# Late-stage rework: output totals opened early in two shared PSUM banks, with late embeddings added there by the vector engine

A Trainium2 kernel in raw Bass, reviewed for correctness before it was run.

## The reference

~~~python
import numpy as np
import jax
import jax.numpy as jnp
def _softmax(x, axis=-1):
    return jax.nn.softmax(x, axis=axis)
def _gelu(x):
    return jax.nn.gelu(x, approximate=True)
def _silu(x):
    return jax.nn.silu(x)
def _sigmoid(x):
    return jax.nn.sigmoid(x)
def _layernorm(x, axis=-1, eps=1e-05):
    m = jnp.mean(x, axis=axis, keepdims=True)
    v = jnp.var(x, axis=axis, keepdims=True)
    return (x - m) / jnp.sqrt(v + eps)
def _scatter_add(tgt, idx, src, axis=0):
    return tgt.at[idx].add(src)
def _segment_sum(src, seg, n):
    return jax.ops.segment_sum(src, seg, n)
kernel_name = 'mk_rec_standalone_d1_rec_r8_31b990'
def setup_inputs(seed: int=0):
    np.random.seed(seed)
    _w = jnp.asarray
    def _rec_inputs():
        import jax
        import jax.numpy as jnp
        _rk = jax.random.key(seed)
        r_numerical = 8.7408e-05 + 1.0001 * jax.random.normal(jax.random.fold_in(_rk, 1), (512, 13), jnp.float32)
        r_cat_features = jnp.stack([jax.random.randint(jax.random.fold_in(jax.random.fold_in(_rk, 2), 0), (512,), 2, 6250, jnp.int32), jax.random.randint(jax.random.fold_in(jax.random.fold_in(_rk, 2), 1), (512,), 0, 49998, jnp.int32), jax.random.randint(jax.random.fold_in(jax.random.fold_in(_rk, 2), 2), (512,), 0, 49999, jnp.int32), jax.random.randint(jax.random.fold_in(jax.random.fold_in(_rk, 2), 3), (512,), 0, 6250, jnp.int32), jax.random.randint(jax.random.fold_in(jax.random.fold_in(_rk, 2), 4), (512,), 0, 49999, jnp.int32), jax.random.randint(jax.random.fold_in(jax.random.fold_in(_rk, 2), 5), (512,), 0, 6250, jnp.int32), jax.random.randint(jax.random.fold_in(jax.random.fold_in(_rk, 2), 6), (512,), 0, 6250, jnp.int32), jax.random.randint(jax.random.fold_in(jax.random.fold_in(_rk, 2), 7), (512,), 1, 49998, jnp.int32), jax.random.randint(jax.random.fold_in(jax.random.fold_in(_rk, 2), 8), (512,), 0, 49991, jnp.int32), jax.random.randint(jax.random.fold_in(jax.random.fold_in(_rk, 2), 9), (512,), 0, 49998, jnp.int32), jax.random.randint(jax.random.fold_in(jax.random.fold_in(_rk, 2), 10), (512,), 2, 49999, jnp.int32), jax.random.randint(jax.random.fold_in(jax.random.fold_in(_rk, 2), 11), (512,), 1, 49998, jnp.int32), jax.random.randint(jax.random.fold_in(jax.random.fold_in(_rk, 2), 12), (512,), 0, 6250, jnp.int32), jax.random.randint(jax.random.fold_in(jax.random.fold_in(_rk, 2), 13), (512,), 2, 49998, jnp.int32), jax.random.randint(jax.random.fold_in(jax.random.fold_in(_rk, 2), 14), (512,), 1, 6250, jnp.int32), jax.random.randint(jax.random.fold_in(jax.random.fold_in(_rk, 2), 15), (512,), 0, 49998, jnp.int32), jax.random.randint(jax.random.fold_in(jax.random.fold_in(_rk, 2), 16), (512,), 0, 6250, jnp.int32), jax.random.randint(jax.random.fold_in(jax.random.fold_in(_rk, 2), 17), (512,), 0, 49997, jnp.int32), jax.random.randint(jax.random.fold_in(jax.random.fold_in(_rk, 2), 18), (512,), 1, 6250, jnp.int32), jax.random.randint(jax.random.fold_in(jax.random.fold_in(_rk, 2), 19), (512,), 1, 49996, jnp.int32), jax.random.randint(jax.random.fold_in(jax.random.fold_in(_rk, 2), 20), (512,), 0, 6250, jnp.int32), jax.random.randint(jax.random.fold_in(jax.random.fold_in(_rk, 2), 21), (512,), 2, 49998, jnp.int32), jax.random.randint(jax.random.fold_in(jax.random.fold_in(_rk, 2), 22), (512,), 0, 6250, jnp.int32), jax.random.randint(jax.random.fold_in(jax.random.fold_in(_rk, 2), 23), (512,), 0, 6250, jnp.int32), jax.random.randint(jax.random.fold_in(jax.random.fold_in(_rk, 2), 24), (512,), 2, 6250, jnp.int32), jax.random.randint(jax.random.fold_in(jax.random.fold_in(_rk, 2), 25), (512,), 0, 49999, jnp.int32)], axis=0)
        return (r_numerical, r_cat_features)
    r_numerical, r_cat_features = _rec_inputs()
    def _L0_rec_setup():
        import jax, jax.numpy as jnp
        import numpy as np
        B, T, V, D, NN = (4096, 26, 6250, 128, 13)
        HID = [256, 128, 1]
        def _glorot(key, shape):
            fan_in, fan_out = (shape[0], shape[1])
            std = np.sqrt(2.0 / (fan_in + fan_out))
            return jax.random.normal(key, shape, jnp.float32) * std
        key = jax.random.key(seed)
        ks = jax.random.split(key, 12)
        inp = {}
        inp['numerical'] = jax.random.normal(ks[0], (B, NN), jnp.float32)
        inp['cat_features'] = jax.random.randint(ks[1], (T, B), 0, V, dtype=jnp.int32)
        inp['tables'] = jax.random.normal(ks[2], (T, V, D), jnp.float32) * 0.01
        inp['w_wide'] = _glorot(ks[3], (NN, 1))
        inp['b_wide'] = jax.random.normal(ks[4], (1,), jnp.float32) * np.sqrt(1.0)
        din = NN + T * D
        inp['W1'] = _glorot(ks[5], (din, HID[0]))
        inp['b1'] = jax.random.normal(ks[6], (HID[0],), jnp.float32) * np.sqrt(1.0 / HID[0])
        inp['W2'] = _glorot(ks[7], (HID[0], HID[1]))
        inp['b2'] = jax.random.normal(ks[8], (HID[1],), jnp.float32) * np.sqrt(1.0 / HID[1])
        inp['W3'] = _glorot(ks[9], (HID[1], HID[2]))
        inp['b3'] = jax.random.normal(ks[10], (HID[2],), jnp.float32) * np.sqrt(1.0 / HID[2])
        return inp
    _L0_rec_all = _L0_rec_setup()
    _L0_rec_in = {k: v for k, v in _L0_rec_all.items() if k in ('tables', 'w_wide', 'b_wide', 'W1', 'b1', 'W2', 'b2', 'W3', 'b3')}
    del _L0_rec_all
    return {'r_numerical': r_numerical, 'r_cat_features': r_cat_features, 'L0_rec_tables': _L0_rec_in['tables'], 'L0_rec_w_wide': _L0_rec_in['w_wide'], 'L0_rec_b_wide': _L0_rec_in['b_wide'], 'L0_rec_W1': _L0_rec_in['W1'], 'L0_rec_b1': _L0_rec_in['b1'], 'L0_rec_W2': _L0_rec_in['W2'], 'L0_rec_b2': _L0_rec_in['b2'], 'L0_rec_W3': _L0_rec_in['W3'], 'L0_rec_b3': _L0_rec_in['b3']}
def reference(r_numerical, r_cat_features, L0_rec_tables, L0_rec_w_wide, L0_rec_b_wide, L0_rec_W1, L0_rec_b1, L0_rec_W2, L0_rec_b2, L0_rec_W3, L0_rec_b3):
    import jax
    import jax.numpy as jnp
    def _L0_rec_ref(numerical, cat_features, tables, w_wide, b_wide, W1, b1, W2, b2, W3, b3):
        import jax, jax.numpy as jnp
        import numpy as np
        B, T, V, D, NN = (4096, 26, 6250, 128, 13)
        HID = [256, 128, 1]
        def _glorot(key, shape):
            fan_in, fan_out = (shape[0], shape[1])
            std = np.sqrt(2.0 / (fan_in + fan_out))
            return jax.random.normal(key, shape, jnp.float32) * std
        emb = jax.vmap(lambda tab, idx: tab[idx])(tables, cat_features)
        emb_btd = jnp.transpose(emb, (1, 0, 2))
        wide_num = jax.nn.relu(numerical @ w_wide + b_wide)
        cat_sum = jnp.sum(emb_btd, axis=1)
        linear_output = cat_sum + wide_num
        x = jnp.concatenate([numerical, emb_btd.reshape(numerical.shape[0], T * D)], axis=1)
        x = jax.nn.relu(x @ W1 + b1)
        x = jax.nn.relu(x @ W2 + b2)
        dnn_output = x @ W3 + b3
        return jax.nn.sigmoid(dnn_output + linear_output)
    y = _L0_rec_ref(r_numerical, r_cat_features, L0_rec_tables, L0_rec_w_wide, L0_rec_b_wide, L0_rec_W1, L0_rec_b1, L0_rec_W2, L0_rec_b2, L0_rec_W3, L0_rec_b3)
    return y
_drawn_inputs = setup_inputs
def setup_inputs(seed=0):
    import zlib
    import numpy as np
    out = dict(_drawn_inputs(seed))
    spreads = {}
    factors = {'L0_rec_b1': 3.356, 'L0_rec_b2': 3.5}
    for name, (base, spread) in spreads.items():
        noise = np.random.default_rng([zlib.crc32(name.encode()), seed]).standard_normal(out[name].shape)
        drawn = base * np.exp(spread * noise) if base else spread * noise
        out[name] = jnp.asarray(drawn.astype(out[name].dtype))
    for name, factor in factors.items():
        out[name] = (out[name] * factor).astype(out[name].dtype)
    return out
~~~

## The kernel before

This version passed the check below.

~~~python
from contextlib import ExitStack
import concourse.bass as bass
from concourse import mybir
F32 = mybir.dt.float32
I32 = mybir.dt.int32
U8 = mybir.dt.uint8
ALU = mybir.AluOpType
ACT = mybir.ActivationFunctionType
P = 128
LATE_TABLES = (23, 24)
LATE = len(LATE_TABLES)
SLOTS = 6
BY_SYNC = [(0, 2), (0, 3)]
BY_SCALAR = [(0, 1)]
REGS = 32
ROWS_A_STEP = 4
PICK_TABLE = 12
PICK_RING = 6
PICK_PIECE = 4
W1_CUTS = [0, 2, 8, 17, 26]
def build(nc, num, cat, tables, w_wide, b_wide, W1, b1, W2, b2, W3, b3, out):
    B, NUM = num.shape
    T, V, D = tables.shape
    H1, H2 = W2.shape
    CH = B // P
    KH = H1 // P
    K0 = NUM + 1
    BODY = T - LATE
    TILES = LATE * CH
    ROW = D * 4
    PER = V // P
    REST = V - PER * P
    BLOCKS = PER + 1
    HALF = CH // 2
    HW = HALF * P
    PIECES = PER // PICK_PIECE + 1
    assert 0 < REST <= P and PER % PICK_PIECE == 0
    assert LATE == 2 and B == CH * P and D == P and H2 == P and KH == 2 and T * CH <= P and W1_CUTS[-1] == T
    assert all(t == 0 for t, c in BY_SYNC + BY_SCALAR)
    OTHERS = [t for t in range(1, T) if t not in LATE_TABLES and t != PICK_TABLE]
    PARTS = [(t, q) for t in OTHERS[:-4] for q in range(2)] + [(0, 0)]
    PARTS += [(t, q) for t in OTHERS[-4:-1] for q in range(2)] + [(0, 1)]
    PARTS += [(t, q) for t in OTHERS[-1:] for q in range(2)]
    LAST = len(PARTS)
    assert HALF == 2 and LAST == (BODY - 1) * 2 and PARTS[0][1] == 0 and PARTS[1][1] == 1
    PICK_PARTS = (2, LAST - 8)
    PICK_END = LAST - 7
    def tiles(i):
        t, q = PARTS[i]
        return [(t, q + 2 * j) for j in range(HALF)]
    def blocks(i):
        lo, hi = PICK_PARTS
        return range((i - lo) * BLOCKS // (hi - lo), (i + 1 - lo) * BLOCKS // (hi - lo)) if lo <= i < hi else range(0)
    def rows_apart(t, c):
        return (t, c) in BY_SYNC + BY_SCALAR
    BODY_TILES = [(0, 0)] + [tile for i in range(LAST) for tile in tiles(i) if tile != (0, 0) and not rows_apart(*tile)]
    assert BODY_TILES[1] == (1, 0)
    def part_of(t, c):
        return PARTS.index((t, c % 2))
    def by_pool(i):
        return sum(not rows_apart(t, c) for t, c in tiles(i))
    rows = tables.rearrange("t v d -> (t v) d")
    row_bytes = tables.bitcast(U8).rearrange("t v d -> t (v d)")
    ctx = ExitStack()
    with ctx:
        def sb(name, shape, dt=F32):
            return ctx.enter_context(nc.sbuf_tensor(name, shape, dt))
        def bank(name):
            return ctx.enter_context(nc.psum_tensor(name, [P, 512], F32))
        def sem(name):
            return ctx.enter_context(nc.semaphore(name))
        def chunk(c):
            return slice(c * P, (c + 1) * P)
        def late_turn(n):
            return turn[(LAST + n) % 2][:, 0:P]
        def first_half(k, q):
            return first_layer[k][q][:, 0:HW]
        def first_chunk(k, c):
            return first_layer[k][c % 2][:, chunk(c // 2)]
        def second_chunk(c):
            return first_layer[0][c % 2][:, HW + c // 2 * P:HW + (c // 2 + 1) * P]
        def total_of(c):
            return total[c % 2][:, 0:D]
        def by_halves(ap):
            return ap.rearrange("x (j q p) -> x q j p", j=HALF, q=2)
        def sum_chunk(c):
            return emb_sum[:, c % 2, chunk(c // 2)]
        first_cat = sb("first_cat", [P, 1], I32)
        next_cat = sb("next_cat", [P, 1], I32)
        next_lim = sb("next_lim", [P, 1])
        next_neg = sb("next_neg", [P, 1])
        next_sum = sb("next_sum", [P, 1])
        next_row = sb("next_row", [P, 1], I32)
        first_lim = sb("first_lim", [P, 1])
        first_neg = sb("first_neg", [P, 1])
        first_row = sb("first_row", [P, 1], I32)
        cat_sb = sb("cat_sb", [T * CH, P], I32)
        cat_lim = sb("cat_lim", [T * CH, P])
        cat_neg = sb("cat_neg", [T * CH, P])
        cat_row = sb("cat_row", [T * CH, P])
        cat_byte = sb("cat_byte", [T * CH, P], I32)
        base = sb("base", [P, T, CH], I32)
        row_idx = sb("row_idx", [P, T * CH], I32)
        ident = sb("ident", [P, P])
        w1 = sb("w1", [P, T, H1])
        w1_num = sb("w1_num", [NUM, H1])
        vec_rows = sb("vec_rows", [KH + 2, P])
        vec_cols = sb("vec_cols", [P, KH + 2])
        b1_col, b2_col, w3_col = vec_cols[:, 0:KH], vec_cols[:, KH:KH + 1], vec_cols[:, KH + 1:KH + 2]
        ones = sb("ones", [P, D])
        w3_wide = sb("w3_wide", [P, D])
        w_wide_sb = sb("w_wide_sb", [K0, 1])
        w2 = sb("w2", [P, KH, H2])
        b3_sb = sb("b3_sb", [P, 1])
        table_warm = sb("table_warm", [1, 1])
        num_sb = sb("num_sb", [P, CH, K0])
        num_t = sb("num_t", [K0, B])
        wide = sb("wide", [P, CH])
        emb = sb("emb", [P, T, CH, D])
        emb_t = sb("emb_t", [P, SLOTS, HW])
        emb_sum = sb("emb_sum", [P, 2, HW])
        late_t = sb("late_t", [P, TILES, P])
        h1 = sb("h1", [P, KH, B])
        h2 = sb("h2", [H2, B])
        y = sb("y", [P, CH, D])
        block_rows = sb("block_rows", [P, BLOCKS, D])
        pick_cat = sb("pick_cat", [P, B], I32)
        pick_lim = sb("pick_lim", [P, B])
        pick_neg = sb("pick_neg", [P, B])
        row_int = sb("row_int", [P, BLOCKS], I32)
        row_no = sb("row_no", [P, BLOCKS])
        hot = sb("hot", [P, PICK_RING, B])
        pick_t = sb("pick_t", [P, B])
        first_layer = [[bank(f"first_layer{k}_{q}") for q in range(2)] for k in range(KH)]
        turn = [bank(f"turn{i}") for i in range(2)]
        total = [bank(f"total{i}") for i in range(2)]
        idx_bank, num_bank = total
        pick_bank, pick_row = total
        wide_cols, vec_place = total[0][:, 0:CH], total[0][:, CH:CH + KH + 2]
        first_loaded = sem("first_loaded")
        next_loaded = sem("next_loaded")
        cat_loaded = sem("cat_loaded")
        num_loaded = sem("num_loaded")
        w1_num_loaded = sem("w1_num_loaded")
        small_loaded = sem("small_loaded")
        w1_loaded = [sem(f"w1_loaded{i}") for i in range(len(W1_CUTS) - 1)]
        ident_steps = sem("ident_steps")
        base_ready = sem("base_ready")
        ones_ready = sem("ones_ready")
        vecs_ready = sem("vecs_ready")
        w3_ready = sem("w3_ready")
        first_steps = sem("first_steps")
        next_steps = sem("next_steps")
        cat_steps = sem("cat_steps")
        index_turned = sem("index_turned")
        rows_ready = sem("rows_ready")
        bytes_ready = sem("bytes_ready")
        fetched = {tile: sem(f"fetched{tile[0]}_{tile[1]}") for tile in BY_SYNC + BY_SCALAR}
        pick_cat_loaded = sem("pick_cat_loaded")
        blocks_loaded = [sem(f"blocks_loaded{i}") for i in range(PIECES)]
        row_int_ready = sem("row_int_ready")
        row_no_ready = sem("row_no_ready")
        pick_steps = sem("pick_steps")
        hot_ready = sem("hot_ready")
        hot_used = sem("hot_used")
        pick_copied = sem("pick_copied")
        pick_added = sem("pick_added")
        num_turned = sem("num_turned")
        num_copied = sem("num_copied")
        wide_done = sem("wide_done")
        vecs_turned = sem("vecs_turned")
        wide_ready = sem("wide_ready")
        gathered = [sem(f"gathered{t}_{q}") for t, q in PARTS]
        turned = sem("turned")
        copied = sem("copied")
        added = sem("added")
        used = sem("used")
        late_gathered = [sem(f"late_gathered{n}") for n in range(TILES)]
        late_turned = sem("late_turned")
        late_copied = sem("late_copied")
        late_added = sem("late_added")
        h1_low_done = sem("h1_low_done")
        h1_high_done = sem("h1_high_done")
        h1_low_ready = sem("h1_low_ready")
        h1_high_ready = sem("h1_high_ready")
        h2_done = sem("h2_done")
        h2_ready = sem("h2_ready")
        final_done = sem("final_done")
        y_ready = sem("y_ready")
        stored = sem("stored")
        SMALL = 7
        def load_piece(eng, i):
            lo, hi = i * PICK_PIECE, (i + 1) * PICK_PIECE
            if hi <= PER:
                eng.dma_start(block_rows[:, lo:hi, :],
                              tables[PICK_TABLE, 0:PER * P, :].rearrange("(p j) d -> p j d", j=PER)[:, lo:hi, :]
                              ).then_inc(blocks_loaded[i], 16)
            else:
                eng.dma_start(block_rows[0:REST, PER, :], tables[PICK_TABLE, PER * P:V, :]).then_inc(blocks_loaded[i], 16)
        def load_places(eng, t, c, lo):
            regs = [eng.alloc_register(f"at{c}_{lo + i}") for i in range(REGS)]
            eng.load(regs, cat_byte[t * CH + c:t * CH + c + 1, lo:lo + REGS])
            return regs
        def fetch_row(eng, reg, t, c, b):
            at = eng.snap(reg, donate=True, min_val=0, max_val=(V - 1) * ROW)
            eng.dma_start(emb[b:b + 1, t, c, :].bitcast(U8), row_bytes[t:t + 1, bass.ds(at, ROW)]
                          ).then_inc(fetched[t, c], 16)
        block = ctx.enter_context(nc.Block(no_gpsimd_drain=True))
        @block.sync
        def _(sp):
            with nc.allow_non_contiguous_dma(reason="one index for each partition"):
                sp.dma_start(first_cat[:, :], cat[0:1, 0:P].rearrange("a p -> p a")).then_inc(first_loaded, 16)
                sp.dma_start(next_cat[:, :], cat[1:2, 0:P].rearrange("a p -> p a")).then_inc(next_loaded, 16)
            for i, loaded in enumerate(w1_loaded):
                lo, hi = W1_CUTS[i], W1_CUTS[i + 1]
                sp.dma_start(w1[:, lo:hi, :], W1[NUM + lo * D:NUM + hi * D, :].rearrange("(t d) n -> d t n", d=D)
                             ).then_inc(loaded, 16)
            sp.wait_ge(bytes_ready, 1)
            for t, c in BY_SYNC:
                for lo in range(0, P, REGS):
                    regs = load_places(sp, t, c, lo)
                    for i in range(REGS):
                        fetch_row(sp, regs[i], t, c, lo + i)
                    del regs
            for c in range(CH):
                sp.wait_ge(y_ready, c + 1)
                sp.dma_start(out[chunk(c), :], y[:, c, :]).then_inc(stored, 16)
            sp.wait_ge(stored, 16 * CH)
        @block.gpsimd
        def _(gp):
            nc.gpsimd.memset(ident[:, :], 0.0).then_inc(ident_steps, 1)
            gp.wait_ge(ident_steps, 1)
            nc.gpsimd.affine_select(out=ident[:, :], in_=ident[:, :], compare_op=ALU.not_equal, fill=1.0,
                                    base=0, pattern=[[-1, P]], channel_multiplier=1).then_inc(ident_steps, 1)
            nc.gpsimd.iota(base[:, :, :], pattern=[[V, T], [0, CH]], base=0,
                           channel_multiplier=0).then_inc(base_ready, 1)
            nc.gpsimd.iota(row_int[:, 0:PER], pattern=[[1, PER]], base=0, channel_multiplier=PER
                           ).then_inc(row_int_ready, 1)
            nc.gpsimd.iota(row_int[:, PER:BLOCKS], pattern=[[1, 1]], base=PER * P, channel_multiplier=1
                           ).then_inc(row_int_ready, 1)
            def gather(t, c, index, landed):
                nc.gpsimd.indirect_dma_start(emb[:, t, c, :], None, rows, bass.IndirectOffsetOnAxis(ap=index, axis=0)
                                             ).then_inc(landed, 16)
            def column(t, c):
                return row_idx[:, t * CH + c:t * CH + c + 1]
            gp.wait_ge(first_steps, 3)
            gather(0, 0, first_row[:, :], gathered[part_of(0, 0)])
            gp.wait_ge(next_steps, 4)
            gather(1, 0, next_row[:, :], gathered[part_of(1, 0)])
            gp.wait_ge(rows_ready, 1)
            for t, c in BODY_TILES[2:]:
                gather(t, c, column(t, c), gathered[part_of(t, c)])
            for n in range(TILES):
                c, g = divmod(n, LATE)
                gather(LATE_TABLES[g], c, column(LATE_TABLES[g], c), late_gathered[n])
        @block.tensor
        def _(pe):
            pe.wait_ge(ident_steps, 2)
            pe.wait_ge(cat_steps, 3)
            nc.tensor.transpose(idx_bank[:, 0:T * CH], cat_row[:, :],
                                ident[0:T * CH, 0:T * CH]).then_inc(index_turned, 1)
            pe.wait_ge(num_loaded, 16)
            pe.wait_ge(ones_ready, 1)
            for c in range(CH):
                mm = nc.tensor.transpose(num_bank[0:K0, chunk(c)], num_sb[:, c, :], ident[:, :])
            mm.then_inc(num_turned, 1)
            pe.wait_ge(num_copied, 1)
            pe.wait_ge(w1_num_loaded, 16)
            for q in range(2):
                cols = by_halves(num_t[0:NUM, :])[:, q, :, :]
                for k in range(KH):
                    nc.tensor.matmul(first_half(k, q), w1_num[:, chunk(k)], cols, start=True, stop=True)
            def turn_part(i):
                if by_pool(i):
                    pe.wait_ge(gathered[i], 16 * by_pool(i))
                if i >= 2:
                    pe.wait_ge(added, i - 1)
                for j, (t, c) in enumerate(tiles(i)):
                    if (t, c) in fetched:
                        pe.wait_ge(fetched[t, c], 16 * P)
                    mm = nc.tensor.transpose(turn[i % 2][:, chunk(j)], emb[:, t, c, :], ident[:, :])
                mm.then_inc(turned, 1)
            def wait_w1(t, seen=set()):
                part = max(i for i, lo in enumerate(W1_CUTS) if lo <= t)
                if part not in seen:
                    pe.wait_ge(w1_loaded[part], 16)
                    seen.add(part)
            def sum_part(i):
                t, q = PARTS[i]
                wait_w1(t)
                pe.wait_ge(copied, i + 1)
                for k in range(KH):
                    mm = nc.tensor.matmul(first_half(k, q), w1[:, t, chunk(k)], emb_t[:, i % SLOTS, :],
                                          start=False, stop=False, skip_group_check=True)
                mm.then_inc(used, 1)
            def pick_block(j):
                if j == 0:
                    pe.wait_ge(vecs_ready, 1)
                if j % PICK_PIECE == 0:
                    pe.wait_ge(blocks_loaded[j // PICK_PIECE], 16)
                pe.wait_ge(hot_ready, j + 1)
                n = P if j < PER else REST
                mm = nc.tensor.matmul(pick_bank[:, :], block_rows[0:n, j, :], hot[0:n, j % PICK_RING, :],
                                      start=(j == 0), stop=(j == PER))
                mm.then_inc(hot_used, 1)
            def sum_picked():
                pe.wait_ge(pick_copied, 1)
                wait_w1(PICK_TABLE)
                for q in range(2):
                    for k in range(KH):
                        nc.tensor.matmul(first_half(k, q), w1[:, PICK_TABLE, chunk(k)], by_halves(pick_t[:, :])[:, q, :, :],
                                         start=False, stop=False, skip_group_check=True)
            def small_products():
                pe.wait_ge(small_loaded, 16 * SMALL)
                for c in range(CH):
                    mm = nc.tensor.matmul(wide_cols[:, c:c + 1], num_t[:, chunk(c)], w_wide_sb[:, :],
                                          start=True, stop=True)
                mm.then_inc(wide_done, 1)
                nc.tensor.transpose(vec_place, vec_rows[:, :],
                                    ident[0:KH + 2, 0:KH + 2]).then_inc(vecs_turned, 1)
            turn_part(0)
            for i in range(LAST):
                if i + 1 < LAST:
                    turn_part(i + 1)
                for j in blocks(i):
                    pick_block(j)
                if i + 1 < LAST:
                    sum_part(i)
                if i == PICK_PARTS[0] - 1:
                    small_products()
                if i == PICK_END:
                    sum_picked()
            def turn_tile(n):
                c, g = divmod(n, LATE)
                pe.wait_ge(late_gathered[n], 16)
                if n < 2:
                    pe.wait_ge(added, LAST - 1 + n)
                else:
                    pe.wait_ge(late_added, n - 1)
                nc.tensor.transpose(late_turn(n), emb[:, LATE_TABLES[g], c, :], ident[:, :]
                                    ).then_inc(late_turned, 1)
            def sum_tile(n):
                c, g = divmod(n, LATE)
                pe.wait_ge(late_copied, n + 1)
                if c >= 2:
                    pe.wait_ge(h2_ready, c - 1)
                for k, done in enumerate([h1_low_done, h1_high_done]):
                    mm = nc.tensor.matmul(first_chunk(k, c), w1[:, LATE_TABLES[g], chunk(k)], late_t[:, n, :],
                                          start=False, stop=False, skip_group_check=True)
                    if g == LATE - 1:
                        mm.then_inc(done, 1)
            def begin_total(c):
                pe.wait_ge(late_added, (c + 1) * LATE)
                if c >= 2:
                    pe.wait_ge(y_ready, c - 1)
                nc.tensor.matmul(total_of(c), sum_chunk(c), ident[:, :], start=True, stop=False, skip_group_check=True)
            def layer2(c):
                for k, ready in enumerate([h1_low_ready, h1_high_ready]):
                    pe.wait_ge(ready, c + 1)
                    mm = nc.tensor.matmul(second_chunk(c), w2[:, k, :], h1[:, k, chunk(c)],
                                          start=False, stop=False, skip_group_check=True)
                mm.then_inc(h2_done, 1)
            def layer3(c):
                pe.wait_ge(h2_ready, c + 1)
                if c == 0:
                    pe.wait_ge(w3_ready, 1)
                nc.tensor.matmul(total_of(c), h2[:, chunk(c)], w3_wide[:, :],
                                 start=False, stop=True, skip_group_check=True).then_inc(final_done, 1)
            for c in range(CH):
                n = c * LATE
                turn_tile(n)
                if c == 0:
                    sum_part(LAST - 1)
                else:
                    sum_tile(n - 1)
                    begin_total(c - 1)
                if c >= 2:
                    layer3(c - 2)
                turn_tile(n + 1)
                sum_tile(n)
                if 1 <= c < CH - 1:
                    layer2(c - 1)
            sum_tile(TILES - 1)
            layer2(CH - 2)
            layer2(CH - 1)
            layer3(CH - 2)
            begin_total(CH - 1)
            layer3(CH - 1)
        @block.vector
        def _(dve):
            nc.vector.memset(num_sb[:, :, NUM:K0], 1.0).then_inc(ones_ready, 1)
            nc.vector.memset(ones[:, :], 1.0).then_inc(ones_ready, 1)
            dve.wait_ge(first_loaded, 16)
            nc.vector.tensor_scalar(first_lim[:, :], first_cat[:, :], float(-V), float(V - 1), ALU.max, ALU.min
                                    ).then_inc(first_steps, 1)
            nc.vector.tensor_scalar(first_neg[:, :], first_cat[:, :], 0.0, float(V), ALU.is_lt, ALU.mult
                                    ).then_inc(first_steps, 1)
            dve.wait_ge(first_steps, 2)
            nc.vector.tensor_tensor(first_row[:, :], first_neg[:, :], first_lim[:, :], ALU.add
                                    ).then_inc(first_steps, 1)
            dve.wait_ge(cat_loaded, 16)
            nc.vector.tensor_scalar(cat_lim[:, :], cat_sb[:, :], float(-V), float(V - 1), ALU.max, ALU.min
                                    ).then_inc(cat_steps, 1)
            nc.vector.tensor_scalar(cat_neg[:, :], cat_sb[:, :], 0.0, float(V), ALU.is_lt, ALU.mult
                                    ).then_inc(cat_steps, 1)
            dve.wait_ge(next_loaded, 16)
            nc.vector.tensor_scalar(next_lim[:, :], next_cat[:, :], float(-V), float(V - 1), ALU.max, ALU.min
                                    ).then_inc(next_steps, 1)
            nc.vector.tensor_scalar(next_neg[:, :], next_cat[:, :], 0.0, float(V), ALU.is_lt, ALU.mult
                                    ).then_inc(next_steps, 1)
            dve.wait_ge(cat_steps, 2)
            nc.vector.tensor_tensor(cat_row[:, :], cat_neg[:, :], cat_lim[:, :], ALU.add).then_inc(cat_steps, 1)
            dve.wait_ge(next_steps, 2)
            nc.vector.tensor_tensor(next_sum[:, :], next_neg[:, :], next_lim[:, :], ALU.add).then_inc(next_steps, 1)
            dve.wait_ge(next_steps, 3)
            nc.vector.tensor_scalar(next_row[:, :], next_sum[:, :], float(V), None, ALU.add).then_inc(next_steps, 1)
            dve.wait_ge(base_ready, 1)
            dve.wait_ge(index_turned, 1)
            nc.vector.tensor_tensor(row_idx[:, :], idx_bank[:, 0:T * CH], base[:, :, :].rearrange("p t c -> p (t c)"),
                                    ALU.add).then_inc(rows_ready, 1)
            nc.vector.tensor_scalar(cat_byte[:, :], cat_row[:, :], float(ROW), None, ALU.mult).then_inc(bytes_ready, 1)
            dve.wait_ge(num_turned, 1)
            nc.vector.tensor_copy(num_t[:, :], num_bank[0:K0, :]).then_inc(num_copied, 1)
            dve.wait_ge(row_int_ready, 2)
            nc.vector.tensor_copy(row_no[:, :], row_int[:, :]).then_inc(row_no_ready, 1)
            dve.wait_ge(pick_cat_loaded, 16)
            nc.vector.tensor_scalar(pick_lim[:, :], pick_cat[:, :], float(-V), float(V - 1), ALU.max, ALU.min
                                    ).then_inc(pick_steps, 1)
            dve.wait_ge(pick_steps, 1)
            nc.vector.tensor_scalar(pick_neg[:, :], pick_lim[:, :], 0.0, float(V), ALU.is_lt, ALU.mult
                                    ).then_inc(pick_steps, 1)
            dve.wait_ge(pick_steps, 2)
            nc.vector.tensor_tensor(pick_row[:, :], pick_neg[:, :], pick_lim[:, :], ALU.add).then_inc(pick_steps, 1)
            dve.wait_ge(pick_steps, 3)
            dve.wait_ge(row_no_ready, 1)
            def hot_block(j):
                if j >= PICK_RING:
                    dve.wait_ge(hot_used, j - PICK_RING + 1)
                nc.vector.tensor_scalar(hot[:, j % PICK_RING, :], pick_row[:, :], row_no[:, j:j + 1], None, ALU.is_equal
                                        ).then_inc(hot_ready, 1)
            def small_steps():
                dve.wait_ge(wide_done, 1)
                dve.wait_ge(vecs_turned, 1)
                dve.wait_ge(small_loaded, 16 * SMALL)
                nc.vector.tensor_scalar(wide[:, :], wide_cols, 0.0, b3_sb[:, 0:1], ALU.max, ALU.add
                                        ).then_inc(wide_ready, 1)
                nc.vector.tensor_copy(vec_cols[:, :], vec_place).then_inc(vecs_ready, 1)
                dve.wait_ge(vecs_ready, 1)
                dve.wait_ge(ones_ready, 2)
                nc.vector.tensor_scalar(w3_wide[:, :], ones[:, :], w3_col, None, ALU.mult).then_inc(w3_ready, 1)
            for j in blocks(PICK_PARTS[0]):
                hot_block(j)
            for i, (_, q) in enumerate(PARTS):
                dve.wait_ge(turned, i + 1)
                if i >= SLOTS:
                    dve.wait_ge(used, i - SLOTS + 1)
                nc.vector.tensor_copy(emb_t[:, i % SLOTS, :], turn[i % 2][:, 0:HW]).then_inc(copied, 1)
                if i < 2:
                    nc.vector.tensor_copy(emb_sum[:, q, :], turn[i][:, 0:HW]).then_inc(added, 1)
                else:
                    dve.wait_ge(added, i)
                    if i > PICK_END:
                        dve.wait_ge(pick_added, 2)
                    nc.vector.tensor_tensor(emb_sum[:, q, :], turn[i % 2][:, 0:HW], emb_sum[:, q, :], ALU.add
                                            ).then_inc(added, 1)
                if i == PICK_PARTS[0] - 1:
                    small_steps()
                if i >= PICK_PARTS[0]:
                    for j in blocks(i + 1):
                        hot_block(j)
                if i == PICK_PARTS[1] - 1:
                    dve.wait_ge(hot_used, BLOCKS)
                    nc.vector.tensor_copy(pick_t[:, :], pick_bank[:, :]).then_inc(pick_copied, 1)
                if i == PICK_END:
                    dve.wait_ge(added, i + 1)
                    for q in range(2):
                        sums = emb_sum[:, q, :].rearrange("d (j p) -> d j p", j=HALF)
                        nc.vector.tensor_tensor(sums, by_halves(pick_bank[:, :])[:, q, :, :], sums, ALU.add
                                                ).then_inc(pick_added, 1)
            def relu_h1_high(c):
                dve.wait_ge(h1_high_done, c + 1)
                nc.vector.tensor_scalar(h1[:, 1, chunk(c)], first_chunk(1, c), b1_col[:, 1:2], 0.0,
                                        ALU.add, ALU.max).then_inc(h1_high_ready, 1)
            def relu_h2(c):
                dve.wait_ge(h2_done, c + 1)
                nc.vector.tensor_scalar(h2[:, chunk(c)], second_chunk(c), b2_col, 0.0, ALU.add, ALU.max
                                        ).then_inc(h2_ready, 1)
            def add_tile(n):
                c, g = divmod(n, LATE)
                dve.wait_ge(late_copied, n + 1)
                if n == 0:
                    dve.wait_ge(added, LAST)
                else:
                    dve.wait_ge(late_added, n)
                nc.vector.tensor_tensor(sum_chunk(c), late_turn(n), sum_chunk(c), ALU.add).then_inc(late_added, 1)
            for c in range(CH):
                add_tile(c * LATE)
                if c >= 1:
                    relu_h1_high(c - 1)
                add_tile(c * LATE + 1)
                if 1 <= c < CH - 1:
                    relu_h2(c - 1)
            relu_h1_high(CH - 1)
            relu_h2(CH - 2)
            relu_h2(CH - 1)
        @block.scalar
        def _(act):
            act.dma_start(cat_sb[:, :], cat.rearrange("t (c p) -> (t c) p", p=P)).then_inc(cat_loaded, 16)
            act.wait_ge(ones_ready, 1)
            act.dma_start(num_sb[:, :, 0:NUM], num.rearrange("(c p) k -> p c k", p=P)).then_inc(num_loaded, 16)
            act.dma_start(w1_num[:, :], W1[0:NUM, :]).then_inc(w1_num_loaded, 16)
            act.dma_start(w_wide_sb[0:NUM, :], w_wide).then_inc(small_loaded, 16)
            act.dma_start(w_wide_sb[NUM:K0, :], b_wide.unsqueeze(0)).then_inc(small_loaded, 16)
            act.dma_start(b3_sb[:, :], b3.partition_broadcast(P)).then_inc(small_loaded, 16)
            act.dma_start(vec_rows[0:KH, :], b1.rearrange("(k p) -> k p", p=P)).then_inc(small_loaded, 16)
            act.dma_start(vec_rows[KH:KH + 1, :], b2.unsqueeze(0)).then_inc(small_loaded, 16)
            act.dma_start(vec_rows[KH + 1:KH + 2, :], W3.rearrange("p a -> a p")).then_inc(small_loaded, 16)
            act.dma_start(w2[:, :, :], W2.rearrange("(k p) n -> p k n", p=P)).then_inc(small_loaded, 16)
            act.dma_start(pick_cat[:, :], cat[PICK_TABLE, :].partition_broadcast(P)).then_inc(pick_cat_loaded, 16)
            act.wait_ge(ident_steps, 2)
            nc.scalar.activation(table_warm[:, :], ident[0:1, 0:1], ACT.Sigmoid)
            act.wait_ge(bytes_ready, 1)
            places = [(t, c, b) for t, c in BY_SCALAR for b in range(P)]
            regs = []
            for i in range(LAST):
                act.wait_ge(turned, i + 1)
                if i < PIECES:
                    load_piece(act, i)
                for t, c, b in places[i * ROWS_A_STEP:(i + 1) * ROWS_A_STEP]:
                    if b % REGS == 0:
                        regs = load_places(act, t, c, b)
                    fetch_row(act, regs.pop(0), t, c, b)
            def copy_tile(n):
                act.wait_ge(late_turned, n + 1)
                nc.scalar.copy(late_t[:, n, :], late_turn(n)).then_inc(late_copied, 1)
            def relu_h1_low(c):
                act.wait_ge(h1_low_done, c + 1)
                nc.scalar.activation(h1[:, 0, chunk(c)], first_chunk(0, c), ACT.Relu,
                                     bias=b1_col[:, 0:1]).then_inc(h1_low_ready, 1)
            def squash(c):
                act.wait_ge(final_done, c + 1)
                nc.scalar.activation(y[:, c, :], total_of(c), ACT.Sigmoid,
                                     bias=wide[:, c:c + 1]).then_inc(y_ready, 1)
            act.wait_ge(vecs_ready, 1)
            act.wait_ge(wide_ready, 1)
            for c in range(CH):
                copy_tile(c * LATE)
                if c >= 1:
                    relu_h1_low(c - 1)
                if c >= 2:
                    squash(c - 2)
                copy_tile(c * LATE + 1)
            relu_h1_low(CH - 1)
            squash(CH - 2)
            squash(CH - 1)
_NAMES = ["r_numerical", "r_cat_features", "L0_rec_tables", "L0_rec_w_wide", "L0_rec_b_wide", "L0_rec_W1",
          "L0_rec_b1", "L0_rec_W2", "L0_rec_b2", "L0_rec_W3", "L0_rec_b3"]
def kernel(**inputs):
    import numpy as np
    import concourse.bacc as bacc
    from concourse import mybir
    from concourse.bass_utils import run_bass_kernel_spmd
    nc = bacc.Bacc("TRN2", target_bir_lowering=False, num_devices=1)
    arrays, args = {}, []
    for name in _NAMES:
        a = np.ascontiguousarray(inputs[name])
        arrays[f"in_{name}"] = a
        args.append(nc.dram_tensor(f"in_{name}", a.shape, mybir.dt.from_np(a.dtype), kind="ExternalInput").ap())
    shape = (inputs["r_numerical"].shape[0], inputs["L0_rec_tables"].shape[2])
    args.append(nc.dram_tensor("out", shape, mybir.dt.float32, kind="ExternalOutput").ap())
    build(nc, *args)
    result = run_bass_kernel_spmd(nc, [arrays], core_ids=[0])
    return result.results[0]["out"]
~~~

## The change

The four output totals are started together, as soon as the body tables have been summed, by transposing `emb_sum` into two PSUM banks with two chunks in each. The two late tables are then added straight from their gathered rows into those totals, so the vector engine no longer reads the transposed late tiles. This takes the late additions off the path that frees the turn banks, and lets layers 2 and 3 be issued earlier in the tail.

~~~diff
--- before.py
+++ after.py
@@ -79,9 +79,9 @@
             return first_layer[k][c % 2][:, chunk(c // 2)]
         def second_chunk(c):
             return first_layer[0][c % 2][:, HW + c // 2 * P:HW + (c // 2 + 1) * P]
         def total_of(c):
-            return total[c % 2][:, 0:D]
+            return total[c % 2][:, c // 2 * D:(c // 2 + 1) * D]
         def by_halves(ap):
             return ap.rearrange("x (j q p) -> x q j p", j=HALF, q=2)
         def sum_chunk(c):
             return emb_sum[:, c % 2, chunk(c // 2)]
@@ -175,8 +175,9 @@
         copied = sem("copied")
         added = sem("added")
         used = sem("used")
         late_gathered = [sem(f"late_gathered{n}") for n in range(TILES)]
+        totals_begun = sem("totals_begun")
         late_turned = sem("late_turned")
         late_copied = sem("late_copied")
         late_added = sem("late_added")
         h1_low_done = sem("h1_low_done")
@@ -335,9 +336,9 @@
                 pe.wait_ge(late_gathered[n], 16)
                 if n < 2:
                     pe.wait_ge(added, LAST - 1 + n)
                 else:
-                    pe.wait_ge(late_added, n - 1)
+                    pe.wait_ge(late_copied, n - 1)
                 nc.tensor.transpose(late_turn(n), emb[:, LATE_TABLES[g], c, :], ident[:, :]
                                     ).then_inc(late_turned, 1)
             def sum_tile(n):
                 c, g = divmod(n, LATE)
@@ -348,21 +349,23 @@
                     mm = nc.tensor.matmul(first_chunk(k, c), w1[:, LATE_TABLES[g], chunk(k)], late_t[:, n, :],
                                           start=False, stop=False, skip_group_check=True)
                     if g == LATE - 1:
                         mm.then_inc(done, 1)
-            def begin_total(c):
-                pe.wait_ge(late_added, (c + 1) * LATE)
-                if c >= 2:
-                    pe.wait_ge(y_ready, c - 1)
-                nc.tensor.matmul(total_of(c), sum_chunk(c), ident[:, :], start=True, stop=False, skip_group_check=True)
+            def begin_totals():
+                pe.wait_ge(added, LAST)
+                for c in range(CH):
+                    mm = nc.tensor.matmul(total_of(c), sum_chunk(c), ident[:, :], start=(c < 2), stop=False,
+                                          skip_group_check=True)
+                mm.then_inc(totals_begun, 1)
             def layer2(c):
                 for k, ready in enumerate([h1_low_ready, h1_high_ready]):
                     pe.wait_ge(ready, c + 1)
                     mm = nc.tensor.matmul(second_chunk(c), w2[:, k, :], h1[:, k, chunk(c)],
                                           start=False, stop=False, skip_group_check=True)
                 mm.then_inc(h2_done, 1)
             def layer3(c):
                 pe.wait_ge(h2_ready, c + 1)
+                pe.wait_ge(late_added, (c + 1) * LATE)
                 if c == 0:
                     pe.wait_ge(w3_ready, 1)
                 nc.tensor.matmul(total_of(c), h2[:, chunk(c)], w3_wide[:, :],
                                  start=False, stop=True, skip_group_check=True).then_inc(final_done, 1)
@@ -370,22 +373,20 @@
                 n = c * LATE
                 turn_tile(n)
                 if c == 0:
                     sum_part(LAST - 1)
+                    begin_totals()
                 else:
+                    if c >= 2:
+                        layer3(c - 2)
                     sum_tile(n - 1)
-                    begin_total(c - 1)
-                if c >= 2:
-                    layer3(c - 2)
+                sum_tile(n)
                 turn_tile(n + 1)
-                sum_tile(n)
-                if 1 <= c < CH - 1:
+                if c >= 1:
                     layer2(c - 1)
             sum_tile(TILES - 1)
-            layer2(CH - 2)
             layer2(CH - 1)
             layer3(CH - 2)
-            begin_total(CH - 1)
             layer3(CH - 1)
         @block.vector
         def _(dve):
             nc.vector.memset(num_sb[:, :, NUM:K0], 1.0).then_inc(ones_ready, 1)
@@ -486,23 +487,24 @@
                 nc.vector.tensor_scalar(h2[:, chunk(c)], second_chunk(c), b2_col, 0.0, ALU.add, ALU.max
                                         ).then_inc(h2_ready, 1)
             def add_tile(n):
                 c, g = divmod(n, LATE)
-                dve.wait_ge(late_copied, n + 1)
-                if n == 0:
-                    dve.wait_ge(added, LAST)
-                else:
+                dve.wait_ge(totals_begun, 1)
+                if c >= 2:
+                    dve.wait_ge(y_ready, c - 1)
+                if n > 0:
                     dve.wait_ge(late_added, n)
-                nc.vector.tensor_tensor(sum_chunk(c), late_turn(n), sum_chunk(c), ALU.add).then_inc(late_added, 1)
+                dve.wait_ge(late_gathered[n], 16)
+                nc.vector.tensor_tensor(total_of(c), total_of(c), emb[:, LATE_TABLES[g], c, :], ALU.add
+                                        ).then_inc(late_added, 1)
             for c in range(CH):
-                add_tile(c * LATE)
                 if c >= 1:
                     relu_h1_high(c - 1)
+                add_tile(c * LATE)
                 add_tile(c * LATE + 1)
-                if 1 <= c < CH - 1:
+                if c >= 1:
                     relu_h2(c - 1)
             relu_h1_high(CH - 1)
-            relu_h2(CH - 2)
             relu_h2(CH - 1)
         @block.scalar
         def _(act):
             act.dma_start(cat_sb[:, :], cat.rearrange("t (c p) -> (t c) p", p=P)).then_inc(cat_loaded, 16)
~~~

## The check

The check is the build for the chip, then a run in the instruction-level simulator with its race detector on. The run must end, and the outputs must be finite and agree with the reference within bounds. The ways it can end:

A. it passes
B. a data race: two accesses to the same memory (SBUF, PSUM or DRAM) that nothing orders, a PSUM bank conflict among them
C. a semaphore race: a wait that different increments can meet, or an increment or clear that is not ordered with a wait and can change what the wait sees
D. deadlock or hang: instructions wait on each other for ever, whether the build finds the cycle, the simulator stops, or the run times out
E. NaN or inf turns up in an output or on the way
F. wrong values: finite, but they differ from the reference by more than the check allows
G. a read of memory that was never written or still holds another tile's data, or an access out of bounds
H. the build refuses the kernel: no space, an operand or instruction that the hardware rules do not allow, or a check of the builder such as low-precision accumulation
I. the chip stops the program with an error

## The review, before the run

The sizes are T=26, LATE=2, CH=4, TILES=8, LAST=46.

**Total banks and written-bits (least trusted).** `total_of(c)` puts c=0 and c=2 in `total[0]` at columns 0–127 and 128–255, and c=1 and c=3 likewise in `total[1]`. Both banks hold old data over all 512 columns: `pick_bank` sums in one, and transposed numerics and then `pick_row` in the other. `start=(c < 2)` makes c=0 and c=1 clear the bits, and c=2 and c=3 write with `start=False`. The Trainium skill's "PSUM — Partial Sum Buffer" says such a start clears the bits of the whole 2 KiB bank on the quadrants written. Here that is all 128 partitions, so c=2 and c=3 overwrite. The issue order 0, 1, 2, 3 is right, and no later start touches either bank.

The same page says vector writes leave the bits alone. `layer3` with `start=False` therefore accumulates onto the value that `add_tile` wrote. A simulator differing on either point would give wrong values.

**Old readers of these banks.** `begin_totals` waits `added, LAST`. DVE waits `pick_added, 2` on every part after PICK_END (39), so the last `pick_bank` reads are finished. The `pick_row` reads precede the `hot_ready` increments that PE waited on. `emb_sum` has no writer after part 45.

**Totals across engines.**
- `add_tile(0)` waits `totals_begun, 1`, which sits on the fourth matmul.
- `layer3(c)` waits `late_added, (c + 1) * LATE`, so both additions have landed.
- For the second chunk of a bank, `add_tile(4)` waits `y_ready, 1` and `add_tile(6)` waits `y_ready, 2`. Each means that `squash` of the earlier chunk, and so its `layer3`, is finished.
- `layer3(2)` waits for 6 additions and `layer3(3)` for 8, so neither can meet an earlier `squash` in its bank.
- Successive in-place additions are separated by `late_added, n`.

**Turn banks.** Only ACT's `copy_tile` now reads `late_turn(n)`. `late_copied, n - 1` covers the copy of tile n-2, the previous user of the bank. Tiles 0 and 1 still wait for `added` 45 and 46.

**First-layer banks.**
- Tiles 4 and 5 return to the q=0 banks after `h2_ready` 1. Tiles 6 and 7 return to the q=1 banks after `h2_ready` 2.
- On DVE, `relu_h1_high(c)` precedes `relu_h2(c)`, so that wait covers the k=1 bank as well.
- `layer2(c)` waits for the low relu before its first write into the k=0 bank.
- Moving `layer2(2)` ahead of `sum_tile(7)` is safe, since they use different q banks.

**Deadlock trace.**
- PE: T0, sum_part(45), totals, S0, T1; T2, S1, S2, T3, L2(0); T4, L3(0), S3, S4, T5, L2(1); T6, L3(1), S5, S6, T7, L2(2); S7, L2(3), L3(2), L3(3).
- S2 needs copy 2. ACT makes it after T2 and before `relu_h1_low(0)`.
- L2(0) needs `relu_h1_high(0)`, which follows only additions 0 and 1.
- L3(0) needs `relu_h2(0)`, which follows additions 2 and 3. These need only gathers and `totals_begun`.
- `squash(0)` follows L3(0) and releases addition 4. L2(1) needs `relu_h1_high(1)`, which comes before that addition.
- S6 needs copy 6, which ACT reaches after `squash(0)` and copy 5. Both are available by then.
- `squash(1)` follows L3(1) and releases addition 6. The tail then drains, with `late_added` reaching 8 and `y_ready` reaching 4.

**Layout and operands.** `sum_chunk(c)` is [D, P]. Multiplied as the stationary operand with the identity, it gives [P, D], the same layout as `emb[:, t, c, :]`. The addition has one PSUM input, one SBUF input and an fp32 PSUM output, all of which are allowed. DVE waits `late_gathered[n], 16` itself.

**Semaphores.** Each one touched has a single incrementing engine or a single DMA. There are about 121 in all.

**Numerics.** Everything is fp32, and only the summation order changes. The row clamp and index path are untouched.

**Residual doubt.** DVE reads and writes a total between `stop=False` and the final `stop=True`. The hardware permits a synchronised mid-group read, and every matmul involved carries `skip_group_check=True`.

Chances: A 88%, B 3%, C 1%, D 2%, E 1%, F 3%, G 1%, H 1%, I 0%.

Forecast: A

## The result

The version passed the check. It also gave the right result on a Trainium2 chip.

## An earlier try

An earlier version of this change failed with a data race:

~~~text
PsumBankConflict: PSUM bank conflict (core 0): PE WRITE(total0) and the earlier DVE WRITE(total0) both use PSUM bank 6, partitions 0-31, and nothing orders them: the earlier instruction is DVE instruction #167 and engine PE is only synchronized with DVE instructions through #166. Two engines may not access one 2048-byte PSUM bank within the same 32-partition quadrant at the same time, reads included and whether or not their bytes overlap (here partitions 0-127 on DVE and 0-127 on PE): the bank is one single-ported RAM per partition and the hardware does not arbitrate. On trn2 the NEFF runs to completion and NRT reports TRAINIUM_NC_ERROR_TYPE_PSUM_COLLISION (NRT_EXEC_COMPLETED_WITH_ERR, code 1004), a colliding read can return corrupted data and a colliding Activation or DVE write is mostly dropped; measured for every pairing of a PE write, an Activation read or write and a DVE read or write in one block, clean across quadrants and across banks. Order the two with a semaphore wait, or put them on different banks. (neuron-cc's scheduler fences such pairs, in a pass concourse does not run; Tile serializes the accesses to each PSUM bank.)
[cut]
~~~

From that version to this one:

~~~diff
--- before.py
+++ after.py
@@ -350,10 +350,12 @@
                                           start=False, stop=False, skip_group_check=True)
                     if g == LATE - 1:
                         mm.then_inc(done, 1)
-            def begin_total(c):
+            def begin_totals():
                 pe.wait_ge(added, LAST)
-                nc.tensor.matmul(total_of(c), sum_chunk(c), ident[:, :], start=(c < 2), stop=False, skip_group_check=True
-                                 ).then_inc(totals_begun, 1)
+                for c in range(CH):
+                    mm = nc.tensor.matmul(total_of(c), sum_chunk(c), ident[:, :], start=(c < 2), stop=False,
+                                          skip_group_check=True)
+                mm.then_inc(totals_begun, 1)
             def layer2(c):
                 for k, ready in enumerate([h1_low_ready, h1_high_ready]):
                     pe.wait_ge(ready, c + 1)
@@ -372,26 +374,16 @@
                 turn_tile(n)
                 if c == 0:
                     sum_part(LAST - 1)
+                    begin_totals()
                 else:
+                    if c >= 2:
+                        layer3(c - 2)
                     sum_tile(n - 1)
-                if c == 1:
-                    begin_total(2)
-                    begin_total(3)
-                if 2 <= c < CH - 1:
-                    layer3(c - 2)
-                if c == CH - 1:
-                    sum_tile(n)
+                sum_tile(n)
                 turn_tile(n + 1)
-                if c == 0:
-                    begin_total(0)
-                    begin_total(1)
-                if c < CH - 1:
-                    sum_tile(n)
-                if 1 <= c < CH - 1:
+                if c >= 1:
                     layer2(c - 1)
-            layer3(CH - 3)
             sum_tile(TILES - 1)
-            layer2(CH - 2)
             layer2(CH - 1)
             layer3(CH - 2)
             layer3(CH - 1)
@@ -496,21 +488,22 @@
                                         ).then_inc(h2_ready, 1)
             def add_tile(n):
                 c, g = divmod(n, LATE)
-                dve.wait_ge(totals_begun, c + 1)
-                dve.wait_ge(late_gathered[n], 16)
+                dve.wait_ge(totals_begun, 1)
+                if c >= 2:
+                    dve.wait_ge(y_ready, c - 1)
                 if n > 0:
                     dve.wait_ge(late_added, n)
+                dve.wait_ge(late_gathered[n], 16)
                 nc.vector.tensor_tensor(total_of(c), total_of(c), emb[:, LATE_TABLES[g], c, :], ALU.add
                                         ).then_inc(late_added, 1)
             for c in range(CH):
-                add_tile(c * LATE)
                 if c >= 1:
                     relu_h1_high(c - 1)
+                add_tile(c * LATE)
                 add_tile(c * LATE + 1)
-                if 1 <= c < CH - 1:
+                if c >= 1:
                     relu_h2(c - 1)
             relu_h1_high(CH - 1)
-            relu_h2(CH - 2)
             relu_h2(CH - 1)
         @block.scalar
         def _(act):
~~~

## Which parts matter

Each of these was run through the same check:

- the change without its part at lines 339 to 339 (from `pe.wait_ge(late_added, n - 1)`) of the kernel before: passed the check

## Why

**The riskiest place is a bank shared by two chunks.** `total_of(c)` now returns `total[c % 2][:, c // 2 * D:(c // 2 + 1) * D]`. Chunks 0 and 2 share `total[0]`, and chunks 1 and 3 share `total[1]`. Three engines use each bank: PE opens and finishes the totals, DVE adds to them, and ACT reads them. Disjoint columns do not help, because the conflict rule is per bank and 32-partition quadrant.

**The earlier try shows what breaks.** There, `begin_total(c)` incremented `totals_begun` once per chunk, and `add_tile` waited `totals_begun, c + 1`. PE issued `begin_total(0)` and `begin_total(1)` in trip c=0, and `begin_total(2)` and `begin_total(3)` in trip c=1. Once `begin_total(0)` was done, DVE could write chunk 0's columns of `total[0]`. PE later wrote chunk 2's columns of the same bank after waiting only for `added, LAST`.

The message fits this. Counted from one, DVE issues 166 compute instructions through the last body addition. The count is 19 setup steps, 49 hot blocks, 3 small steps, 92 for the 46 parts, 1 `pick_t` copy and 2 pick additions. Instruction #167 is then the first `add_tile`, and "only synchronized with DVE instructions through #166" is the `added, LAST` wait. The conflicting PE write is therefore most likely `begin_total(2)`.

**Opening the banks, in this version.** All four opening matmuls are issued together, and only the last carries `mm.then_inc(totals_begun, 1)`. DVE waits `totals_begun, 1` before any addition, so no opening write can meet one.

**Second use of a bank.** For c=2 and c=3, `dve.wait_ge(y_ready, c - 1)` holds the addition until `squash(c - 2)` has read the bank. That squash waits for `final_done`, so `layer3(c - 2)` is finished too. In the other direction, `layer3` waits `late_added, (c + 1) * LATE`. The earlier try's `add_tile` had no `y_ready` wait. By the code, addition 4 was then unordered with `layer3(0)` and `squash(0)`, but the printed message does not reach that pair. This version without the `y_ready` wait was not run.

**No cycle.** On DVE, `relu_h2(0)` stands in trip c=1, before addition 4 in trip c=2. Addition 4 waits for `squash(0)`, which waits for `layer3(0)`, which waits for `relu_h2(0)`. Placing `relu_h2(0)` after addition 4 would close a cycle (not run). Addition 6 waits for `squash(1)` in the same way, and `relu_h2(1)` stands before it.

**Written-bits.** `start=(c < 2)` clears each bank once. Chunks 2 and 3 then find clear bits and overwrite the old `pick_bank` sums and `pick_row` values. A start on chunk 2 as well would clear chunk 0's bits, and `layer3(0)` would replace the sum instead of adding to it (not run). DVE's additions leave the bits set, so `layer3` with `start=False` accumulates.

**The turn-bank wait is not the only guard of the turn banks.** The version with `late_added, n - 1` restored at that line passed. PE order explains it: `sum_tile(n - 2)` always precedes `turn_tile(n)` and already waits `late_copied, n - 1`. Tile 4 follows sum 2, and tile 7 follows sum 5. DVE no longer reads these banks at this stage, so that earlier wait is enough whichever wait stands at this line.

**What stays open.** The repair from the earlier try changed several things at once. No run isolates the single increment, the `y_ready` wait or the reordered relus. The flags and DVE's own `late_gathered` wait were not varied either.

## On a chip

The version gave the right result on a Trainium2 chip, so the mid-group additions by the vector engine and the shared written-bits worked there as well as in the simulator. A simulator pass alone would have rested, for both, on the Trainium skill's "PSUM — Partial Sum Buffer", which says vector writes leave the bits alone and one start clears the whole bank on the quadrants written. Nothing shown says how many chip runs were made or with which inputs.

## The review in hindsight

The forecast was right. The step that decided it is "`add_tile(0)` waits `totals_begun, 1`, which sits on the fourth matmul", together with the `y_ready` lines for the second chunk of each bank. The earlier try failed with a PE write and a DVE write on `total0`, the kind of pair that the first of these steps closes.

The review gave its least trust to the written-bits and did not say why the fourth matmul matters: an increment on the bank's first opening matmul would leave the bank's other opening write unordered.

For tiles 2 to 7 it named only `late_copied, n - 1` as the guard of the turn banks. That wait does cover the copy, but the run with the old wait restored passed, because `sum_tile(n - 2)` already waits for the same copy earlier on PE. The review's own PE trace contained that order.

## What to carry to other kernels

When two results are packed into one PSUM bank, order engines by the bank and not by the columns each result owns. A "begun" semaphore must cover every opening write to the bank before another engine touches any part of it, or a later opening write must itself be ordered after the other engines' earlier accesses to the bank, and after the opening writes each access for the second tenant must be ordered with the other engines' accesses for the first, its last reader included. If both accumulations are open at once, check that no start after the first one clears the bank's written-bits. When a wait is changed, look for an earlier wait on the same engine that already implies it before treating the new one as the guard.
